# Splitting the expert token gather into two halves of experts and overlapping the second half with the first experts' matmuls, with tensor-engine warm-up matmuls before the gather

A Trainium2 kernel in raw Bass, reviewed for correctness before it was run.

## The reference

~~~python
import numpy as np
import jax
import jax.numpy as jnp
def _softmax(x, axis=-1):
    return jax.nn.softmax(x, axis=axis)
def _gelu(x):
    return jax.nn.gelu(x, approximate=True)
def _silu(x):
    return jax.nn.silu(x)
def _sigmoid(x):
    return jax.nn.sigmoid(x)
def _layernorm(x, axis=-1, eps=1e-05):
    m = jnp.mean(x, axis=axis, keepdims=True)
    v = jnp.var(x, axis=axis, keepdims=True)
    return (x - m) / jnp.sqrt(v + eps)
def _scatter_add(tgt, idx, src, axis=0):
    return tgt.at[idx].add(src)
def _segment_sum(src, seg, n):
    return jax.ops.segment_sum(src, seg, n)
kernel_name = 'mk_macaron_d1_jaxref_r8_591c04'
def setup_inputs(seed: int=0):
    np.random.seed(seed)
    _w = jnp.asarray
    def _L0_attn_setup():
        import math
        import jax, jax.numpy as jnp
        import numpy as np
        PI = math.pi
        PHI = (1 + math.sqrt(5)) / 2
        B, T, D, H = (4, 128, 128, 16)
        DH = D // H
        def _chamber_beta_init(n_heads, layer_depth=0.5):
            lo = layer_depth * 0.5
            hi = 0.5 + layer_depth * 0.5
            frac = np.arange(n_heads) / max(n_heads - 1, 1)
            depth = lo + frac * (hi - lo)
            return (0.5 + 0.2 * (1.0 - 2.0 * depth)).astype(np.float32)
        key = jax.random.key(seed)
        ks = jax.random.split(key, 10)
        s = 0.02
        x = jax.random.normal(ks[0], (B, T, D), dtype=jnp.float32)
        Wa = jax.random.normal(ks[1], (D, H), jnp.float32) * s
        ba = jnp.zeros((H,), jnp.float32)
        We = jax.random.normal(ks[2], (D, H), jnp.float32) * s
        be = jnp.zeros((H,), jnp.float32)
        Wi = jax.random.normal(ks[3], (D, D), jnp.float32) * s
        Wo = jax.random.normal(ks[4], (D, D), jnp.float32) * s
        Wv = jax.random.normal(ks[5], (D, D), jnp.float32) * s
        Wout = jax.random.normal(ks[6], (D, D), jnp.float32) * s
        chi = jnp.ones((H,), jnp.float32)
        beta_p = jnp.asarray(_chamber_beta_init(H))
        iv_p = jnp.full((H,), 0.5, jnp.float32)
        ov_p = jnp.full((H,), 0.5, jnp.float32)
        return {'x': x, 'Wa': Wa, 'ba': ba, 'We': We, 'be': be, 'Wi': Wi, 'Wo': Wo, 'Wv': Wv, 'Wout': Wout, 'chi': chi, 'beta_p': beta_p, 'iv_p': iv_p, 'ov_p': ov_p}
    _L0_attn_in = _L0_attn_setup()
    def _L0_ffn_setup():
        import jax, jax.numpy as jnp
        import numpy as np
        B, S, D = (4, 512, 128)
        E, I = (8, 256)
        CAPACITY = 2
        K = max(1, int(S / E * CAPACITY))
        key = jax.random.key(seed)
        k1, k2, k3, k4, k5 = jax.random.split(key, 5)
        x = jax.random.normal(k1, (B, S, D), dtype=jnp.float32)
        gate_w = jax.random.normal(k2, (D, E), dtype=jnp.float32) * 0.006
        Wg = jax.random.normal(k3, (E, D, I), dtype=jnp.float32) * 0.02
        Wu = jax.random.normal(k4, (E, D, I), dtype=jnp.float32) * 0.02
        Wd = jax.random.normal(k5, (E, I, D), dtype=jnp.float32) * 0.02
        return {'x': x, 'gate_w': gate_w, 'Wg': Wg, 'Wu': Wu, 'Wd': Wd}
    _L0_ffn_in = _L0_ffn_setup()
    _d = {'L0_attn_x': _L0_attn_in['x'], 'L0_attn_Wa': _L0_attn_in['Wa'], 'L0_attn_ba': _L0_attn_in['ba'], 'L0_attn_We': _L0_attn_in['We'], 'L0_attn_be': _L0_attn_in['be'], 'L0_attn_Wi': _L0_attn_in['Wi'], 'L0_attn_Wo': _L0_attn_in['Wo'], 'L0_attn_Wv': _L0_attn_in['Wv'], 'L0_attn_Wout': _L0_attn_in['Wout'], 'L0_attn_chi': _L0_attn_in['chi'], 'L0_attn_beta_p': _L0_attn_in['beta_p'], 'L0_attn_iv_p': _L0_attn_in['iv_p'], 'L0_attn_ov_p': _L0_attn_in['ov_p'], 'L0_ffn_gate_w': _L0_ffn_in['gate_w'], 'L0_ffn_Wg': _L0_ffn_in['Wg'], 'L0_ffn_Wu': _L0_ffn_in['Wu'], 'L0_ffn_Wd': _L0_ffn_in['Wd']}
    _x0 = _d['L0_attn_x']
    _d['L0_attn_x'] = jax.random.normal(jax.random.fold_in(jax.random.key(seed), 1), (4, 512, 128), dtype=_x0.dtype)
    del _x0
    return _d
def reference(L0_attn_x, L0_attn_Wa, L0_attn_ba, L0_attn_We, L0_attn_be, L0_attn_Wi, L0_attn_Wo, L0_attn_Wv, L0_attn_Wout, L0_attn_chi, L0_attn_beta_p, L0_attn_iv_p, L0_attn_ov_p, L0_ffn_gate_w, L0_ffn_Wg, L0_ffn_Wu, L0_ffn_Wd):
    def _L0_attn_ref(x, Wa, ba, We, be, Wi, Wo, Wv, Wout, chi, beta_p, iv_p, ov_p):
        import math
        import jax, jax.numpy as jnp
        import numpy as np
        PI = math.pi
        PHI = (1 + math.sqrt(5)) / 2
        B, T, D, H = (4, 128, 128, 16)
        DH = D // H
        def _chamber_beta_init(n_heads, layer_depth=0.5):
            lo = layer_depth * 0.5
            hi = 0.5 + layer_depth * 0.5
            frac = np.arange(n_heads) / max(n_heads - 1, 1)
            depth = lo + frac * (hi - lo)
            return (0.5 + 0.2 * (1.0 - 2.0 * depth)).astype(np.float32)
        Bb, Tt, Dd = x.shape
        Hh = Wa.shape[1]
        dh = Dd // Hh
        scale = math.sqrt(dh)
        aperture = jax.nn.sigmoid(x @ Wa + ba)
        expression = jax.nn.sigmoid(x @ We + be)
        inner = (x @ Wi).reshape(Bb, Tt, Hh, dh).transpose(0, 2, 1, 3)
        outer = (x @ Wo).reshape(Bb, Tt, Hh, dh).transpose(0, 2, 1, 3)
        alignment = jnp.einsum('bhqd,bhkd->bhqk', inner, outer) / scale
        attn_align = jax.nn.softmax(alignment, axis=-1)
        attn = attn_align * aperture.transpose(0, 2, 1)[..., :, None] * expression.transpose(0, 2, 1)[..., None, :]
        attn = attn / (attn.sum(axis=-1, keepdims=True) + 1e-08)
        v = (x @ Wv).reshape(Bb, Tt, Hh, dh).transpose(0, 2, 1, 3)
        converged = jnp.einsum('bhqk,bhkd->bhqd', attn, v)
        beta = jax.nn.sigmoid(beta_p)[None, :, None, None]
        iv = jax.nn.sigmoid(iv_p)[None, :, None, None]
        ov = jax.nn.sigmoid(ov_p)[None, :, None, None]
        angle = PI * beta
        ca, sa = (jnp.cos(angle), jnp.sin(angle))
        x_in = converged * iv
        half = dh // 2
        xr, xi = (x_in[..., :half], x_in[..., half:])
        chambered = jnp.concatenate([xr * ca - xi * sa, xr * sa + xi * ca], axis=-1) * ov
        rotated = chambered * jnp.tanh(chi)[None, :, None, None]
        combined = rotated.transpose(0, 2, 1, 3).reshape(Bb, Tt, Dd)
        return combined @ Wout
    def _L0_ffn_ref(x, gate_w, Wg, Wu, Wd):
        import jax, jax.numpy as jnp
        import numpy as np
        B, S, D = (4, 512, 128)
        E, I = (8, 256)
        CAPACITY = 2
        K = max(1, int(S / E * CAPACITY))
        logits = jnp.einsum('bsd,de->bse', x, gate_w)
        affinity = jax.nn.softmax(logits, axis=-1)
        affinity_T = jnp.transpose(affinity, (0, 2, 1))
        gating, index = jax.lax.top_k(affinity_T, K)
        b_idx = jnp.arange(x.shape[0])[:, None, None]
        x_sel = x[b_idx, index]
        g = jnp.einsum('bekd,edi->beki', x_sel, Wg)
        u = jnp.einsum('bekd,edi->beki', x_sel, Wu)
        h = jax.nn.silu(g) * u
        out = jnp.einsum('beki,eid->bekd', h, Wd)
        contrib = out * gating[..., None]
        x_out = jnp.zeros_like(x).at[b_idx, index].add(contrib)
        return x_out
    x = L0_attn_x
    x = x + 0.5 * _L0_ffn_ref(_layernorm(x, axis=-1), L0_ffn_gate_w, L0_ffn_Wg, L0_ffn_Wu, L0_ffn_Wd)
    x = x + _L0_attn_ref(_layernorm(x, axis=-1), L0_attn_Wa, L0_attn_ba, L0_attn_We, L0_attn_be, L0_attn_Wi, L0_attn_Wo, L0_attn_Wv, L0_attn_Wout, L0_attn_chi, L0_attn_beta_p, L0_attn_iv_p, L0_attn_ov_p)
    x = x + 0.5 * _L0_ffn_ref(_layernorm(x, axis=-1), L0_ffn_gate_w, L0_ffn_Wg, L0_ffn_Wu, L0_ffn_Wd)
    return x
_drawn_inputs = setup_inputs
def setup_inputs(seed=0):
    import zlib
    import numpy as np
    out = dict(_drawn_inputs(seed))
    spreads = {'L0_attn_ba': (0.0, 2.0),
     'L0_attn_be': (0.0, 0.8),
     'L0_attn_chi': (1.0, 0.6),
     'L0_attn_iv_p': (0.5, 0.6),
     'L0_attn_ov_p': (0.5, 0.6)}
    factors = {'L0_attn_Wa': 64.0,
     'L0_attn_We': 8.0,
     'L0_attn_Wi': 8.0,
     'L0_attn_Wo': 8.0,
     'L0_attn_Wv': 8.0,
     'L0_attn_Wout': 8.0,
     'L0_attn_beta_p': 8.0,
     'L0_ffn_gate_w': 8.0,
     'L0_ffn_Wg': 8.0,
     'L0_ffn_Wu': 8.0,
     'L0_ffn_Wd': 8.0}
    for name, (base, spread) in spreads.items():
        noise = np.random.default_rng([zlib.crc32(name.encode()), seed]).standard_normal(out[name].shape)
        drawn = base * np.exp(spread * noise) if base else spread * noise
        out[name] = jnp.asarray(drawn.astype(out[name].dtype))
    for name, factor in factors.items():
        out[name] = (out[name] * factor).astype(out[name].dtype)
    return out
~~~

## The kernel before

This version passed the check below.

Parts that the change does not touch are left out, as marked.

~~~python
import math
from contextlib import ExitStack
import concourse.bass as bass
from concourse import mybir
P = 128
F32 = mybir.dt.float32
F32R = mybir.dt.float32r
F16 = mybir.dt.float16
BF16 = mybir.dt.bfloat16
U32 = mybir.dt.uint32
I32 = mybir.dt.int32
ALU = mybir.AluOpType
ACT = mybir.ActivationFunctionType
AX = mybir.AxisListType
LOWEST = -3.0e38
LN_EPS = 1e-5
SUM_EPS = 1e-8
class Steps:
    def __init__(self, eng, sem, turn=0, per=0):
        self.eng, self.sem, self.before, self.n, self.per = eng, sem, turn * per, 0, per
    def did(self, ins):
        self.n += 1
# ... lines 23 to 27 left out
def macaron_block(nc, x_in, Wa, ba, We, be, Wi, Wo, Wv, Wout, chi, beta_p, iv_p, ov_p, gate_w, Wg, Wu, Wd, out):
    B, S, D = x_in.shape
    H = Wa.shape[1]
    DH = D // H
    E, _, I = Wg.shape
    K = max(1, int(S / E * 2))
    C = S // P
    CL = C // 2
    T = B * C
    BE = B * E
    MI = I // P
    G = 4
    HG = H // G
    PARTS = 4
    ROWS = PARTS * DH
    TILE = P // 2
    MAX_ROW = TILE - 1
    PAIRS = HG // 2
    VW = 32
    SCORE_SCALE = 1.0 / math.sqrt(DH)
    assert D == P and K == P and S == 512 and DH == 8 and H == 16 and MI == 2 and E == 8 and BE == 32
    with ExitStack() as ctx:
        def sb(name, shape, dt=F32):
            return ctx.enter_context(nc.sbuf_tensor(name, shape, dt))
        def sem(name):
            return ctx.enter_context(nc.semaphore(name))
# ... lines 54 to 139 left out
        parts_dram = nc.dram_tensor("parts_dram", [2, B, H, DH, PARTS, S], F32, kind="Internal").ap()
        k_rows_dram = nc.dram_tensor("k_rows_dram", [TILE - ROWS, G * PAIRS * S], F32, kind="Internal").ap()
        ps = ctx.enter_context(nc.psum_tensor("ps", [P, 8, 512], F32))
# ... lines 143 to 197 left out
        RING = 3
# ... lines 199 to 201 left out
            (heads_turned, 2), (heads_normed, 1)]
        MAX_UNITS = HG * C
        EXP_UNITS = C * HG
        STACK_DMAS = 2 * 2 * 16
        def ring_bank(step, u):
            return (MAX_UNITS * step + u) % RING
        def max_unit(u):
            return u // HG, (u + 1) % HG
        def ring_wait(n, step, u, first_step):
            return n * MAX_UNITS + (u + 1 + (RING - 1 if step == first_step and u == 0 else 0))
        TURN_BANK, OUT_BANK = (0, 0, 0, 4), (1, 1, 1, 5)
        HEADS_AT, TURN_AT = 3, 4
        NORM_AT = 9
        def after(i, o, per, more=0):
            return i * (2 * per) + (per * o + more)
        def pick_bank(n):
            return 2 + 2 * (n % 3)
        block = ctx.enter_context(nc.Block())
        @block.sync
        def _(sp):
            for b in range(B):
                sp.dma_start(x[:, b * C:(b + 1) * C, :], x_in[b].rearrange("(c p) d -> p c d", p=P)).then_inc(x_loaded[b], 16)
            sp.dma_start(gate_sb[:], gate_w).then_inc(gate_loaded, 16)
            def load_expert(l, e, u):
                sp.dma_start(w_gu[:, u:u + 1, 0, :], Wg.rearrange("e d i -> d e i")[:, bass.ds(e, 1), :]).then_inc(expert_loaded[l][u], 16)
                sp.dma_start(w_gu[:, u:u + 1, 1, :], Wu.rearrange("e d i -> d e i")[:, bass.ds(e, 1), :]).then_inc(expert_loaded[l][u], 16)
                sp.dma_start(wd_sb[:, u:u + 1], Wd.rearrange("e (m p) d -> p e m d", p=P)[:, bass.ds(e, 1)]).then_inc(expert_loaded[l][u], 16)
            load_expert(0, 0, 0)
            load_expert(0, 1, 1)
            for dst, src in ((wi_sb[:], Wi), (wo_sb[:], Wo), (wvae_sb[:, 0:D], Wv), (wvae_sb[:, D:D + H], Wa),
                             (wvae_sb[:, D + H:], We), (wout_sb[:], Wout),
                             (bias_row[:, D:D + H], ba.rearrange("(a h) -> a h", a=1).broadcast_to([P, H])),
                             (bias_row[:, D + H:], be.rearrange("(a h) -> a h", a=1).broadcast_to([P, H]))):
                sp.dma_start(dst, src).then_inc(attn_weights_loaded, 16)
            for n, param in enumerate((beta_p, iv_p, ov_p, chi)):
                each_row = param.rearrange("(h r a) -> h r a", r=1, a=1).broadcast_to([H, DH, 1])
                sp.dma_start(head_params[:, n:n + 1], each_row).then_inc(attn_weights_loaded, 16)
            sp.wait_ge(consts_made, 7)
            quarter_rows = k_rows_dram.rearrange("r (q n t) -> (r q) n t", q=4, t=S // 2)
            sp.dma_start(quarter_rows, zeros[:].bitcast(F32).unsqueeze(1).broadcast_to([P, 4, S // 2])).then_inc(k_rows_stored, 16)
            sp.wait_ge(k_rows_stored, 16)
            sp.wait_ge(ones_row_made, 1)
            sp.dma_start(k_rows_dram[TILE - ROWS - 1:TILE - ROWS].rearrange("r (a t) -> r a t", t=64),
                         ones_row[:].unsqueeze(1).broadcast_to([1, G * PAIRS * S // 64, 64])).then_inc(k_rows_stored, 16)
            def load_experts(l):
                with sp.Fori(1, E // 2) as i:
                    for u in range(2):
                        sp.wait_ge(down_done[l], 2 * i + (u - 1))
                        load_expert(l, 2 * i + u, u)
            load_experts(0)
            def store_parts(b):
                for half, (parts, ready, stored) in enumerate(((part_hi, qk_hi_ready, hi_stored), (part_lo, qk_lo_ready, lo_stored))):
                    for qk in range(2):
                        blocks = parts_dram[qk, b].rearrange("h d (m n) t -> m n (h d) t", m=2)
                        sp.wait_ge(ready, 2 * b + qk + 1)
                        twice = blocks[half] if qk == 0 else blocks[:, half]
                        sp.dma_start(twice.rearrange("n r t -> r n t"),
                                     parts[:, b % 2, qk, :].bitcast(F32).unsqueeze(1).broadcast_to([P, 2, S])).then_inc(stored[b % 2][qk], 16)
            def load_stacks(b, g):
                for qk, stack in enumerate((q_stack, k_stack)):
# ... lines 262 to 309 left out
        def _(pool):
# ... lines 311 to 326 left out
            nc.gpsimd.iota(row_i[:, 0:1], pattern=[[0, 1]], base=0, channel_multiplier=1).then_inc(consts_made, 1)
            nc.gpsimd.memset(zeros[:], 0.0).then_inc(consts_made, 1)
            nc.gpsimd.iota(facts[:, :, :, :, 0], pattern=[[0, C], [0, BE]], base=0, channel_multiplier=1,
                           allow_small_or_imprecise_dtypes=True).then_inc(consts_made, 1)
# ... lines 331 to 337 left out
            def halves(l):
                for b in range(B):
                    t = slice(b * C, (b + 1) * C)
                    pool.wait_ge(xn_ready[2 * l], C * (b + 1))
                    nc.gpsimd.tensor_copy(xn_hi[:, t], xn[:, t]).then_inc(pool_halves[l], 1)
                    pool.wait_ge(pool_halves[l], b + 1)
                    nc.gpsimd.tensor_tensor(xn_lo[:, t], xn[:, t], xn_hi[:, t], ALU.subtract).then_inc(halves_ready[l], 1)
            def affinity_parts(l):
                parts = facts[:].rearrange("p (h cl) b e w -> p cl h (b e) w", cl=CL)
# ... lines 347 to 351 left out
                for n in range(3):
                    for cl in range(CL):
                        last = nc.gpsimd.tensor_copy(parts[:, cl, :, :, 2 + n], sources[n][:, cl])
                        last.then_inc(pool_facts[l] if n < 2 else facts_ready[l], 1)
                    if n < 2:
                        done += CL
# ... lines 358 to 379 left out
            def extend_values(b):
                for g in range(G):
                    if not isinstance(b, int):
                        pool.wait_ge(probs_used, b * (C * G) + (C * (g - G) + 2 * C))
                    heads = slice(g * HG, (g + 1) * HG)
                    ex = expression[:, bass.ds(b * C, C), heads].unsqueeze(3)
                    v = vae[:, bass.ds(b * C, C), g * HG * DH:(g + 1) * HG * DH].rearrange("p c (j d) -> p c j d", d=DH)
                    nc.gpsimd.tensor_tensor(v_ext[:, g, :, :, 0:DH], v, ex.broadcast_to([P, C, HG, DH]), ALU.mult).then_inc(values_ready, 1)
                    nc.gpsimd.tensor_copy(v_ext[:, g, :, :, DH:DH + 1], ex).then_inc(values_ready, 1)
            extend_values(0)
            with pool.Fori(1, B) as b:
                extend_values(b)
            halves(1)
# ... lines 393 to 395 left out
        def _(act):
            def root(n, b):
                t = slice(b * C, (b + 1) * C)
                act.wait_ge(var_ready[n], C * (b + 1))
                nc.scalar.activation(std[:, t], mean_var[:, t, 1], ACT.Sqrt, bias=norm_eps[:]).then_inc(std_ready[n], 1)
            def copy_xnT(n, b):
                act.wait_ge(xn_turned[n], b + 1)
                nc.scalar.copy(xnT[:, b, :], ps[:, b, :]).then_inc(xnT_ready[n], 1)
            def rotation():
                act.wait_ge(attn_weights_loaded, 16 * 12)
                nc.scalar.activation(hp[:, 0:3], head_params[:, 0:3], ACT.Exp, scale=-1.0).then_inc(act_rot, 1)
                nc.scalar.activation(hp[:, 3:4], head_params[:, 3:4], ACT.Tanh).then_inc(act_rot, 1)
                act.wait_ge(rot_ready, 1)
                nc.scalar.activation(hp[:, 10:12], hp[:, 8:10], ACT.Sin).then_inc(act_rot, 1)
            def round_weights(l, i, o):
                u = o % 2
                act.wait_ge(expert_loaded[l][u], 48 * i + 48 * (o // 2) + 48)
                if o > 1:
                    act.wait_ge(gate_up_done[l], after(i, o, 2 * MI, -2 * MI))
                nc.scalar.copy(w_hi[:, u].rearrange("p k i -> p (k i)"), w_gu[:, u].rearrange("p k i -> p (k i)")).then_inc(w_hi_ready[l], 1)
            def route(l):
                act.wait_ge(shifted_ready[l], 1)
                nc.scalar.activation(expo[:], shifted[:], ACT.Exp).then_inc(exp_ready[l], 1)
                if l == 0:
                    rotation()
                round_weights(l, 0, 0)
                round_weights(l, 0, 1)
                for n in range(2 * B):
                    b, first = n // 2, 4 * (n % 2)
                    act.wait_ge(gathered[l], n + 1)
                    for k, picked in enumerate((picked_hi, picked_lo)):
                        nc.scalar.copy(picked[:, first:first + 4, b, :],
                                       ps[:, pick_bank(n) + k, :].rearrange("p (e s) -> p e s", e=4)).then_inc(picked_ready[l], 1)
            def experts(l):
                def silus(i, o):
                    for m in range(MI):
                        act.wait_ge(gate_up_done[l], after(i, o, 2 * MI, 2 * m + 1))
                        act.wait_ge(hidden_ready[l], after(i, o, MI, m + 1))
                        nc.scalar.activation(silu[:, m, :], ps[:, 4 + 2 * m, :], ACT.Silu).then_inc(silu_ready[l], 1)
                def copy_down(i, o):
                    act.wait_ge(down_done[l], after(i, o, 1, 1))
                    nc.scalar.copy(down_out[:], ps[:, 6, :]).then_inc(down_copied[l], 1)
                silus(0, 0)
                with act.Fori(0, E // 2 - 1) as i:
                    for o in (1, 2):
                        copy_down(i, o - 1)
                        silus(i, o)
                        round_weights(l, i, o + 1)
                copy_down(0, E - 2)
                silus(0, E - 1)
                copy_down(0, E - 1)
                for b in range(B):
                    act.wait_ge(scattered[l], b + 1)
                    nc.scalar.mul(moeT[:, b, :], ps[:, b, :], 0.5).then_inc(moeT_ready[l], 1)
            act.wait_ge(eps_made, 1)
            root(0, 0)
            for b in range(B):
                if b < B - 1:
                    root(0, b + 1)
# ... lines 455 to 457 left out
            def copy_qk_hi(b):
                for qk in range(2):
                    act.wait_ge(qk_projected, 2 * b + qk + 1)
                    if b >= 2:
                        act.wait_ge(hi_stored[b % 2][qk], 16 * (b // 2))
                    nc.scalar.copy(part_hi[:, b % 2, qk, :], ps[:, 4 + qk, :]).then_inc(qk_hi_ready, 1)
            def copy_max_rows(n, slot):
                act.wait_ge(max_turned, n + 1)
                nc.scalar.copy(max_rows[:, slot, :], ps[0:HG * C, 7, 0:P]).then_inc(max_rows_ready, 1)
            root(1, 0)
            copy_xnT(1, 0)
# ... lines 469 to 478 left out
            copy_max_rows(0, 0)
            act.wait_ge(vae_ready, T // 2)
            nc.scalar.activation(gate_exp, vae[:, :, D:], ACT.Exp, scale=-1.0).then_inc(gate_exp_ready, 1)
            def copy_heads(n, slot):
                act.wait_ge(probs_used, n * C + 2 * C)
                act.wait_ge(heads_turned, n + 1)
                nc.scalar.copy(heads_out[:, slot, :], ps[:, 6, :]).then_inc(heads_copied, 1)
            def attend(b, step, has_before, has_next):
                n, g = b * G + step, step % G
                for u in range(EXP_UNITS):
                    act.wait_ge(scores_ready, n * EXP_UNITS + (u + 2))
                    if u % HG == 0:
                        act.wait_ge(probs_used, n * C + (u // HG + 1))
                    nc.scalar.activation(probs[:, u // HG, u % HG, :], ps[:, RING + ring_bank(step, u), :],
                                         ACT.Exp, scale=SCORE_SCALE).then_inc(probs_ready, 1)
# ... lines 494 to 514 left out
        def _(dve):
# ... lines 516 to 530 left out
            def rotation_angles(steps):
# ... lines 532 to 548 left out
                steps.settle()
                nc.vector.tensor_scalar(hp[:, 9:10], hp[:, 7:8], math.pi / 2, None, ALU.add).then_inc(rot_ready, 1)
            def rotation_rows(steps):
                steps.did(nc.vector.tensor_tensor(hp[:, 12:13], hp[:, 5:6], hp[:, 6:7], ALU.mult))
# ... lines 553 to 563 left out
                nc.vector.scalar_tensor_tensor(out=w_rot[:], in0=ps[:, 7, 0:D], scalar=hp[:, 14:15], in1=w_rot[:],
                                               op0=ALU.mult, op1=ALU.add).then_inc(rot_ready, 1)
            def route(l):
                steps = Steps(dve, dve_route[l])
# ... lines 568 to 571 left out
                steps.settle()
                nc.vector.tensor_tensor(sh, logits, top[:].unsqueeze(2).broadcast_to([P, T, E]), ALU.subtract).then_inc(shifted_ready[l], 1)
                dve.wait_ge(exp_ready[l], 1)
                steps.did(nc.vector.tensor_reduce(total[:], ex, AX.X, ALU.add))
                steps.settle()
                steps.did(nc.vector.reciprocal(rtotal[:], total[:]))
                steps.settle()
                nc.vector.tensor_tensor(af, ex, rtotal[:].unsqueeze(2).broadcast_to([P, T, E]), ALU.mult).then_inc(affinity_ready[l], 1)
                if l == 0:
                    rot_steps = Steps(dve, dve_rot)
# ... lines 582 to 585 left out
                for r in range(K // 8):
                    now, then, eight = work[:, r % 2, :], work[:, (r + 1) % 2, :], slice(8 * r, 8 * r + 8)
                    steps.did(nc.vector.max(out=values[:, eight], in_=now))
                    steps.settle()
                    if r < K // 8 - 1:
                        steps.did(nc.vector.match_replace(out=then, in_to_replace=values[:, eight], in_values=now, imm_value=LOWEST))
                        steps.settle()
                steps.did(nc.vector.tensor_copy(flipped[:], values[BE:2 * BE, ::-1]))
                steps.settle()
                steps.did(nc.vector.tensor_tensor(flipped[:], flipped[:], values[0:BE, :], ALU.max))
                steps.settle()
                steps.did(nc.vector.tensor_reduce(threshold[:], flipped[:], AX.X, ALU.min))
                steps.settle()
                nc.vector.tensor_copy(threshold_row[:], threshold[:].broadcast_to([BE, P])).then_inc(threshold_ready[l], 1)
                if l == 0:
                    rotation_rows(rot_steps)
                dve.wait_ge(threshold_turned[l], 1)
                aff = affinity[:].rearrange("p cl h b e -> p cl h (b e)")
                for kind, op in enumerate((ALU.is_gt, ALU.is_equal)):
                    for h in range(2):
                        nc.vector.tensor_tensor(marks[:, kind, CL * h:CL * h + CL], aff[:, :, h],
                                                ps[:, 6, 0:BE].unsqueeze(1).broadcast_to([P, CL, BE]), op).then_inc(marks_ready[l], 1)
                dve.wait_ge(marks_counted[l], 1)
                before = ps[:, 0, 0:2 * (C + 1) * BE].rearrange("p (k c r) -> p k c r", k=2, c=C + 1)
                left = equals_left[:].unsqueeze(1).broadcast_to([P, C, BE])
                steps.did(nc.vector.tensor_scalar(equals_left[:], before[:, 0, C], -1.0, float(K), ALU.mult, ALU.add))
                steps.settle()
                steps.did(nc.vector.tensor_tensor(equal_taken[:], before[:, 1, 0:C], left, ALU.is_lt))
                steps.did(nc.vector.tensor_tensor(equals_before[:], before[:, 1, 0:C], left, ALU.min))
                steps.settle()
                steps.did(nc.vector.tensor_tensor(equal_taken[:], equal_taken[:], marks[:, 1], ALU.mult))
                steps.did(nc.vector.tensor_tensor(slot_before[:], before[:, 0, 0:C], equals_before[:], ALU.add))
                steps.settle()
                steps.did(nc.vector.tensor_tensor(taken[:], equal_taken[:], marks[:, 0], ALU.add))
                steps.settle()
                nc.vector.scalar_tensor_tensor(out=slot[:], in0=slot_before[:], scalar=1.0, in1=taken[:],
                                               op0=ALU.add, op1=ALU.mult).then_inc(slot_ready[l], 1)
                dve.wait_ge(slot_ready[l], 1)
                for b in range(B):
                    for c in range(C):
                        nc.vector.tensor_tensor(pick[:, b, c], slot_row[:].unsqueeze(1).broadcast_to([P, E, K]),
                                                slot[:, c, b * E:(b + 1) * E].unsqueeze(2).broadcast_to([P, E, K]),
                                                ALU.is_equal).then_inc(pick_ready[l], 1)
                dve.wait_ge(facts_gathered[l], 1)
                facts_by_slot = ps[:, 1, 0:5 * BE].rearrange("p (r w) -> p r w", w=5)
                nc.vector.tensor_reduce(indexT[:].rearrange("p b e -> p (b e)"), facts_by_slot[:, :, 0:2], AX.X, ALU.add).then_inc(slot_facts_ready[l], 1)
                nc.vector.tensor_reduce(gateT[:].rearrange("p b e -> p (b e)"), facts_by_slot[:, :, 2:5], AX.X, ALU.add).then_inc(slot_facts_ready[l], 1)
            def experts(l):
                def make_place(i, o):
                    u = o % 2
                    dve.wait_ge(scatter_done[l], after(i, o, 1, 1))
                    for b in range(B):
                        nc.vector.tensor_scalar(place[:, u, b, :], token_row[:], indexT[:, b, bass.ds(2 * i + o, 1)], None,
                                                ALU.is_equal).then_inc(place_ready[l], 1)
                def gate_times_up(i, o):
                    u = o % 2
                    for m in range(MI):
                        dve.wait_ge(silu_ready[l], after(i, o, MI, m + 1))
                        dve.wait_ge(gate_up_done[l], after(i, o, 2 * MI, 2 * m + 2))
                        nc.vector.tensor_tensor(hidden[:, u, m, :], silu[:, m, :], ps[:, 5 - m, :], ALU.mult).then_inc(hidden_ready[l], 1)
                def weigh(i, o, before=True):
                    u = o % 2
                    dve.wait_ge(down_turned[l], after(i, o, 1, 1))
                    if before:
                        dve.wait_ge(scatter_ready[l], after(i, o, 2))
                    nc.vector.tensor_tensor(weighted[:], ps[:, 7, :].rearrange("p (b d) -> p b d", b=B),
                                            gateT[:, :, bass.ds(2 * i + o, 1)].broadcast_to([P, B, D]), ALU.mult).then_inc(weighted_ready[l], 1)
                    dve.wait_ge(weighted_ready[l], after(i, o, 1, 2))
                    dve.wait_ge(scatter_done[l], after(i, o, 1, 1))
                    nc.vector.tensor_copy(wy_hi[:, u], weighted[:]).then_inc(scatter_ready[l], 1)
                    dve.wait_ge(scatter_ready[l], after(i, o, 2, 1))
                    nc.vector.tensor_tensor(wy_lo[:, u], weighted[:], wy_hi[:, u].bitcast(F32), ALU.subtract).then_inc(scatter_ready[l], 1)
                gate_times_up(0, 0)
                dve.wait_ge(slot_facts_ready[l], 2)
                make_place(0, 0)
                gate_times_up(0, 1)
                weigh(0, 0, before=False)
                make_place(0, 1)
                with dve.Fori(0, E // 2 - 1) as i:
                    for o in (2, 3):
                        gate_times_up(i, o)
                        weigh(i, o - 1)
                        make_place(i, o)
                weigh(0, E - 1)
            def add_moe(l, b):
                dve.wait_ge(moe_turned[l], b + 1)
                xs = x[:, b * C:(b + 1) * C, :].rearrange("p c d -> p (c d)")
                nc.vector.tensor_tensor(xs, xs, ps[:, 4 + b, :], ALU.add).then_inc(x_added[l], 1)
            def take_max(n, step, u):
                g = step % G
                qt, j = max_unit(u)
                dve.wait_ge(max_scores_ready, n * MAX_UNITS + (u + 1))
                col = 2 * (j % 2) + j // 2
                nc.vector.tensor_reduce(neg_max[:, g, col, qt:qt + 1], ps[:, ring_bank(step, u), :], AX.X, ALU.max, negate=True).then_inc(max_taken, 1)
            def take_maxima(n, units):
                for u in units:
# ... lines 682 to 698 left out
            def add_bias(b):
                for w in range(2):
                    n = 2 * b + w
                    dve.wait_ge(vae_projected, n + 1)
                    nc.vector.tensor_tensor(vae[:, 2 * n:2 * n + 2, :], ps[:, 6 + w, 0:2 * (D + 2 * H)].rearrange("p (t f) -> p t f", t=2),
                                            bias_row[:].unsqueeze(1).broadcast_to([P, 2, D + 2 * H]), ALU.add).then_inc(vae_ready, 1)
            steps = Steps(dve, dve_norm[1])
            add_moe(0, 0)
# ... lines 707 to 726 left out
            dve.wait_ge(gate_exp_ready, 1)
            nc.vector.tensor_scalar(gate_one, gate_exp, 1.0, None, ALU.add).then_inc(gate_one_ready, 1)
            dve.wait_ge(gate_one_ready, 1)
            nc.vector.reciprocal(expression[:], gate_one[:, :, H:]).then_inc(gates_ready, 1)
# ... lines 731 to 770 left out
            def add_attention(b):
                dve.wait_ge(attention_out, b + 1)
                xs = x[:, b * C:(b + 1) * C, :].rearrange("p c d -> p (c d)")
                nc.vector.tensor_tensor(xs, xs, ps[:, OUT_BANK[b], :], ALU.add).then_inc(x_attended, 1)
                dve.wait_ge(x_attended, b + 1)
                norm_stats(2, b, norm_steps)
# ... lines 777 to 796 left out
            for b in range(B):
                add_moe(1, b)
        @block.tensor
        def _(pe):
            def chunk(c):
                return slice(c * P, (c + 1) * P)
            def turn_xn(n, b):
                for c in range(C):
                    pe.wait_ge(xn_ready[n], C * b + c + 1)
                    last = nc.tensor.transpose(ps[:, b, chunk(c)], xn[:, C * b + c, :], ident[:])
                last.then_inc(xn_turned[n], 1)
            def logits(l, b):
                pe.wait_ge(xnT_ready[2 * l], b + 1)
                for c in range(C):
                    col = ((c % CL * 2 + c // CL) * B + b) * E
                    last = nc.tensor.matmul(ps[:, 4, col:col + E], xnT[:, b, chunk(c)], gate_sb[:], start=True, stop=True)
                last.then_inc(logits_ready[l], 1)
            def route(l):
                pe.wait_ge(affinity_ready[l], 1)
                for cl in range(CL):
                    last = nc.tensor.transpose(ps[0:2 * BE, 5, chunk(cl)], affinity[:, cl].rearrange("p h b e -> p (h b e)"), ident[:])
                last.then_inc(affinity_turned[l], 1)
                if l == 0:
                    pe.wait_ge(swap_ready, 2)
                    pe.wait_ge(attn_weights_loaded, 16 * 12)
                    nc.tensor.matmul(ps[:, 7, 0:D], swap_rows[:], wout_sb[:], start=True, stop=True).then_inc(wout_swapped, 1)
                pe.wait_ge(threshold_ready[l], 1)
                nc.tensor.transpose(ps[:, 6, 0:BE], threshold_row[:], ident[0:BE, 0:BE]).then_inc(threshold_turned[l], 1)
                pe.wait_ge(consts_made, 7)
                pe.wait_ge(marks_ready[l], 4)
                before = ps[:, 0, 0:2 * (C + 1) * BE].rearrange("p (k c r) -> p k c r", k=2, c=C + 1)
                nc.tensor.matmul(before[:, :, 0:1], earlier[:], marks[:, :, 0:1], start=True, stop=True, skip_group_check=True)
                nc.tensor.matmul(before[:, :, 1:C + 1], ones[:], marks[:], start=True, stop=False, skip_group_check=True)
                nc.tensor.matmul(before[:, :, 1:C], earlier[:], marks[:, :, 1:C], start=False, stop=False, skip_group_check=True)
                for lag in range(2, C + 1):
                    last = nc.tensor.matmul(before[:, :, lag:C + 1], ones[:], marks[:, :, 0:C + 1 - lag], start=False, stop=lag == C, skip_group_check=True)
                last.then_inc(marks_counted[l], 1)
                if l == 0:
                    pe.wait_ge(rot_ready, 2)
                for b in range(B):
                    pe.wait_ge(halves_ready[l], b + 1)
                    if b == 0:
                        pe.wait_ge(facts_ready[l], CL)
                    for hf in range(2):
                        n = 2 * b + hf
                        if n >= 3:
                            pe.wait_ge(picked_ready[l], 2 * (n - 2))
                        for c in range(C):
                            pe.wait_ge(pick_ready[l], C * b + c + 1)
                            for k, half in enumerate((xn_hi, xn_lo)):
                                last = nc.tensor.matmul(ps[:, pick_bank(n) + k, :], half[:, C * b + c, :], pick[:, b, c, 4 * hf:4 * hf + 4, :],
                                                        start=(c == 0), stop=(c == C - 1))
                        last.then_inc(gathered[l], 1)
                    for e in range(E):
                        col = 5 * (b * E + e)
                        for c in range(C):
                            last = nc.tensor.matmul(ps[:, 1, col:col + 5], pick[:, b, c, e, :], facts[:, c, b, e, :], start=(c == 0), stop=(c == C - 1))
                last.then_inc(facts_gathered[l], 1)
            def experts(l):
                pe.wait_ge(picked_ready[l], 4 * B)
                def gate_up(i, o):
                    u = o % 2
                    pe.wait_ge(w_lo_ready[l], after(i, o, 1, 1))
                    tokens_hi, tokens_lo = (a[:, bass.ds(2 * i + o, 1)].rearrange("p e b s -> p (e b s)") for a in (picked_hi, picked_lo))
                    def product(bank, k, cols):
                        nc.tensor.matmul(ps[:, bank, :], w_hi[:, u, k, cols], tokens_hi, start=True, stop=False)
                        nc.tensor.matmul(ps[:, bank, :], w_hi[:, u, k, cols], tokens_lo, start=False, stop=False)
                        nc.tensor.matmul(ps[:, bank, :], w_lo[:, u, k, cols], tokens_hi, start=False, stop=True).then_inc(gate_up_done[l], 1)
                    for m in range(MI):
                        cols = slice(m * P, (m + 1) * P)
                        if m == 1 and o > 0:
                            pe.wait_ge(down_copied[l], after(i, o, 1))
                        product(4 + 2 * m, 0, cols)
                        if m == 1:
                            pe.wait_ge(silu_ready[l], after(i, o, MI, 1))
                        product(5 - m, 1, cols)
                def down(i, o):
                    u = o % 2
                    pe.wait_ge(hidden_ready[l], after(i, o, MI, 2 * MI))
                    for m in range(MI):
                        last = nc.tensor.matmul(ps[:, 6, :], wd_sb[:, u, m, :], hidden[:, u, m, :], start=(m == 0), stop=(m == MI - 1))
                    last.then_inc(down_done[l], 1)
                def turn_down(i, o):
                    pe.wait_ge(down_copied[l], after(i, o, 1, 1))
                    pe.wait_ge(weighted_ready[l], after(i, o, 1, 1))
                    for b in range(B):
                        last = nc.tensor.transpose(ps[:, 7, chunk(b)], down_out[:, chunk(b)], ident[:])
                    last.then_inc(down_turned[l], 1)
                def scatter(i, o, final):
                    u = o % 2
                    pe.wait_ge(place_ready[l], after(i, o, B, B))
                    pe.wait_ge(scatter_ready[l], after(i, o, 2, 2))
                    for b in range(B):
                        nc.tensor.matmul(ps[:, b, :], wy_hi[:, u, b, :], place[:, u, b, :], start=False, stop=False, skip_group_check=True)
                        last = nc.tensor.matmul(ps[:, b, :], wy_lo[:, u, b, :], place[:, u, b, :], start=False, stop=final, skip_group_check=True)
                        if final:
                            last.then_inc(scattered[l], 1)
                    if not final:
                        last.then_inc(scatter_done[l], 1)
                gate_up(0, 0)
                pe.wait_ge(slot_facts_ready[l], 2)
                for b in range(B):
                    nc.tensor.matmul(ps[:, b, :], zeros[:, 0:P], zeros[:], start=True, stop=True)
                down(0, 0)
                gate_up(0, 1)
                turn_down(0, 0)
                with pe.Fori(0, E // 2 - 1) as i:
                    for o in (1, 2):
                        down(i, o)
                        gate_up(i, o + 1)
                        turn_down(i, o)
                        scatter(i, o - 1, False)
                down(0, E - 1)
                turn_down(0, E - 1)
                scatter(0, E - 2, False)
                scatter(0, E - 1, True)
                pe.wait_ge(weighted_ready[l], E + 1)
                for b in range(B):
                    pe.wait_ge(moeT_ready[l], b + 1)
                    for c in range(C):
                        last = nc.tensor.transpose(ps[:, 4 + b, chunk(c)], moeT[:, b, chunk(c)], ident[:])
                    last.then_inc(moe_turned[l], 1)
            pe.wait_ge(ident_made, 1)
# ... lines 920 to 927 left out
            def project_qk(b):
                pe.wait_ge(xnT_ready[1], b + 1)
                if b == 0:
                    pe.wait_ge(x_added[0], 2)
                for qk, w in enumerate((wi_sb, wo_sb)):
                    if b > 0:
                        pe.wait_ge(qk_lo_ready, 2 * (b - 1) + qk + 1)
                    nc.tensor.matmul(ps[:, 4 + qk, :], w[:], xnT[:, b, :], start=True, stop=True).then_inc(qk_projected, 1)
            def project_vae(b):
                pe.wait_ge(xnT_ready[1], b + 1)
# ... lines 938 to 965 left out
            def turn_max(n, g, normed):
# ... lines 967 to 969 left out
                of_heads = neg_max[:, g].rearrange("p h c -> p (h c)")
                nc.tensor.transpose(ps[0:HG * C, 7, 0:P], of_heads, ident[:]).then_inc(max_turned, 1)
            def scores(n, step, u):
                g, c, j = step % G, u // HG, u % HG
# ... lines 974 to 986 left out
            def turn_heads(n, g, rows):
# ... lines 988 to 992 left out
                last.then_inc(heads_turned, 1)
            def attend(b, step, first=False, last_batch=False):
                g, n = step % G, b * G + step
                pe.wait_ge(max_rows_loaded[g], (b + step // G) * 32 + 32)
# ... lines 997 to 1072 left out
_INS = ["L0_attn_x", "L0_attn_Wa", "L0_attn_ba", "L0_attn_We", "L0_attn_be", "L0_attn_Wi", "L0_attn_Wo", "L0_attn_Wv",
        "L0_attn_Wout", "L0_attn_chi", "L0_attn_beta_p", "L0_attn_iv_p", "L0_attn_ov_p", "L0_ffn_gate_w", "L0_ffn_Wg",
        "L0_ffn_Wu", "L0_ffn_Wd"]
_OUTS = [((4, 512, 128), "float32")]
def kernel(**inputs):
# ... lines 1078 to 1083 left out
    for name in _INS:
        a = _np.ascontiguousarray(inputs[name])
        arrays[f"in_{name}_dram"] = a
        args.append(nc.dram_tensor(f"in_{name}_dram", a.shape, _mybir.dt.from_np(a.dtype), kind="ExternalInput").ap())
    for i, (shape, dtype) in enumerate(_OUTS):
        dt = _mybir.dt.from_np(_np.dtype(dtype))
        args.append(nc.dram_tensor(f"out_{i}_dram", shape, dt, kind="ExternalOutput").ap())
# ... lines 1091 to 1095 left out
~~~

## The change

The routing stage gathered tokens for all eight experts before any expert could start. The new version gathers experts 0–3 for all batches first and starts the expert pipeline on them. It then slips the picks, gathers, copies and slot facts of experts 4–7 between the first two experts' gate/up and down products. PSUM pairs are reassigned through `pick_banks`, and the scalar engine's first loop trip is peeled to place the extra copies. Eight zero matmuls keep the tensor engine busy while the first picks are made.

~~~diff
--- before.py
+++ after.py
@@ -213,10 +213,14 @@
         HEADS_AT, TURN_AT = 3, 4
         NORM_AT = 9
         def after(i, o, per, more=0):
             return i * (2 * per) + (per * o + more)
-        def pick_bank(n):
-            return 2 + 2 * (n % 3)
+        EH = E // 2
+        WARM_UP = 8
+        def pick_banks(b, hf):
+            if hf == 0:
+                return ((2, 3), (4, 5), (6, 7))[b % 3]
+            return ((2, 3), (0, 7))[b % 2]
         block = ctx.enter_context(nc.Block())
         @block.sync
         def _(sp):
             for b in range(B):
@@ -419,14 +423,15 @@
                 if l == 0:
                     rotation()
                 round_weights(l, 0, 0)
                 round_weights(l, 0, 1)
-                for n in range(2 * B):
-                    b, first = n // 2, 4 * (n % 2)
-                    act.wait_ge(gathered[l], n + 1)
-                    for k, picked in enumerate((picked_hi, picked_lo)):
-                        nc.scalar.copy(picked[:, first:first + 4, b, :],
-                                       ps[:, pick_bank(n) + k, :].rearrange("p (e s) -> p e s", e=4)).then_inc(picked_ready[l], 1)
+                for b in range(B):
+                    copy_picked(l, b, 0)
+            def copy_picked(l, b, hf):
+                act.wait_ge(gathered[l], B * hf + b + 1)
+                for bank, picked in zip(pick_banks(b, hf), (picked_hi, picked_lo)):
+                    nc.scalar.copy(picked[:, EH * hf:EH * hf + EH, b, :],
+                                   ps[:, bank, :].rearrange("p (e s) -> p e s", e=EH)).then_inc(picked_ready[l], 1)
             def experts(l):
                 def silus(i, o):
                     for m in range(MI):
                         act.wait_ge(gate_up_done[l], after(i, o, 2 * MI, 2 * m + 1))
@@ -435,9 +440,19 @@
                 def copy_down(i, o):
                     act.wait_ge(down_done[l], after(i, o, 1, 1))
                     nc.scalar.copy(down_out[:], ps[:, 6, :]).then_inc(down_copied[l], 1)
                 silus(0, 0)
-                with act.Fori(0, E // 2 - 1) as i:
+                copy_picked(l, 0, 1)
+                copy_down(0, 0)
+                copy_picked(l, 1, 1)
+                silus(0, 1)
+                copy_picked(l, 2, 1)
+                copy_picked(l, 3, 1)
+                round_weights(l, 0, 2)
+                copy_down(0, 1)
+                silus(0, 2)
+                round_weights(l, 0, 3)
+                with act.Fori(1, E // 2 - 1) as i:
                     for o in (1, 2):
                         copy_down(i, o - 1)
                         silus(i, o)
                         round_weights(l, i, o + 1)
@@ -621,16 +636,21 @@
                 nc.vector.scalar_tensor_tensor(out=slot[:], in0=slot_before[:], scalar=1.0, in1=taken[:],
                                                op0=ALU.add, op1=ALU.mult).then_inc(slot_ready[l], 1)
                 dve.wait_ge(slot_ready[l], 1)
                 for b in range(B):
-                    for c in range(C):
-                        nc.vector.tensor_tensor(pick[:, b, c], slot_row[:].unsqueeze(1).broadcast_to([P, E, K]),
-                                                slot[:, c, b * E:(b + 1) * E].unsqueeze(2).broadcast_to([P, E, K]),
-                                                ALU.is_equal).then_inc(pick_ready[l], 1)
-                dve.wait_ge(facts_gathered[l], 1)
-                facts_by_slot = ps[:, 1, 0:5 * BE].rearrange("p (r w) -> p r w", w=5)
-                nc.vector.tensor_reduce(indexT[:].rearrange("p b e -> p (b e)"), facts_by_slot[:, :, 0:2], AX.X, ALU.add).then_inc(slot_facts_ready[l], 1)
-                nc.vector.tensor_reduce(gateT[:].rearrange("p b e -> p (b e)"), facts_by_slot[:, :, 2:5], AX.X, ALU.add).then_inc(slot_facts_ready[l], 1)
+                    make_picks(l, b, 0)
+            def make_picks(l, b, hf):
+                at, of_slots = slice(EH * hf, EH * hf + EH), slice(b * E + EH * hf, b * E + EH * hf + EH)
+                for c in range(C):
+                    nc.vector.tensor_tensor(pick[:, b, c, at], slot_row[:].unsqueeze(1).broadcast_to([P, EH, K]),
+                                            slot[:, c, of_slots].unsqueeze(2).broadcast_to([P, EH, K]),
+                                            ALU.is_equal).then_inc(pick_ready[l], 1)
+            def read_facts(l, hf):
+                dve.wait_ge(facts_gathered[l], hf + 1)
+                by_slot = ps[:, 1, 0:5 * BE].rearrange("p (b e w) -> p b e w", b=B, w=5)
+                at = slice(EH * hf, EH * hf + EH)
+                nc.vector.tensor_reduce(indexT[:, :, at], by_slot[:, :, at, 0:2], AX.X, ALU.add).then_inc(slot_facts_ready[l], 1)
+                nc.vector.tensor_reduce(gateT[:, :, at], by_slot[:, :, at, 2:5], AX.X, ALU.add).then_inc(slot_facts_ready[l], 1)
             def experts(l):
                 def make_place(i, o):
                     u = o % 2
                     dve.wait_ge(scatter_done[l], after(i, o, 1, 1))
@@ -654,12 +674,18 @@
                     dve.wait_ge(scatter_done[l], after(i, o, 1, 1))
                     nc.vector.tensor_copy(wy_hi[:, u], weighted[:]).then_inc(scatter_ready[l], 1)
                     dve.wait_ge(scatter_ready[l], after(i, o, 2, 1))
                     nc.vector.tensor_tensor(wy_lo[:, u], weighted[:], wy_hi[:, u].bitcast(F32), ALU.subtract).then_inc(scatter_ready[l], 1)
+                make_picks(l, 0, 1)
+                read_facts(l, 0)
+                make_picks(l, 1, 1)
                 gate_times_up(0, 0)
                 dve.wait_ge(slot_facts_ready[l], 2)
                 make_place(0, 0)
+                make_picks(l, 2, 1)
                 gate_times_up(0, 1)
+                make_picks(l, 3, 1)
+                read_facts(l, 1)
                 weigh(0, 0, before=False)
                 make_place(0, 1)
                 with dve.Fori(0, E // 2 - 1) as i:
                     for o in (2, 3):
@@ -832,29 +858,35 @@
                     last = nc.tensor.matmul(before[:, :, lag:C + 1], ones[:], marks[:, :, 0:C + 1 - lag], start=False, stop=lag == C, skip_group_check=True)
                 last.then_inc(marks_counted[l], 1)
                 if l == 0:
                     pe.wait_ge(rot_ready, 2)
+                for _ in range(WARM_UP):
+                    nc.tensor.matmul(ps[:, 2, :], zeros[:, 0:P], zeros[:], start=True, stop=True)
+                pe.wait_ge(facts_ready[l], CL)
                 for b in range(B):
                     pe.wait_ge(halves_ready[l], b + 1)
-                    if b == 0:
-                        pe.wait_ge(facts_ready[l], CL)
-                    for hf in range(2):
-                        n = 2 * b + hf
-                        if n >= 3:
-                            pe.wait_ge(picked_ready[l], 2 * (n - 2))
-                        for c in range(C):
-                            pe.wait_ge(pick_ready[l], C * b + c + 1)
-                            for k, half in enumerate((xn_hi, xn_lo)):
-                                last = nc.tensor.matmul(ps[:, pick_bank(n) + k, :], half[:, C * b + c, :], pick[:, b, c, 4 * hf:4 * hf + 4, :],
-                                                        start=(c == 0), stop=(c == C - 1))
-                        last.then_inc(gathered[l], 1)
-                    for e in range(E):
-                        col = 5 * (b * E + e)
-                        for c in range(C):
-                            last = nc.tensor.matmul(ps[:, 1, col:col + 5], pick[:, b, c, e, :], facts[:, c, b, e, :], start=(c == 0), stop=(c == C - 1))
-                last.then_inc(facts_gathered[l], 1)
+                    gather(l, b, 0)
+            def gather(l, b, hf):
+                if hf == 0 and b == 3:
+                    pe.wait_ge(picked_ready[l], 2)
+                if hf == 1:
+                    pe.wait_ge(picked_ready[l], 2 * B + 2 * max(b - 1, 0))
+                for c in range(C):
+                    pe.wait_ge(pick_ready[l], B * C * hf + C * b + c + 1)
+                    for bank, half in zip(pick_banks(b, hf), (xn_hi, xn_lo)):
+                        last = nc.tensor.matmul(ps[:, bank, :], half[:, C * b + c, :], pick[:, b, c, EH * hf:EH * hf + EH, :],
+                                                start=(c == 0), stop=(c == C - 1))
+                last.then_inc(gathered[l], 1)
+                if hf == 1 and b == 0:
+                    pe.wait_ge(slot_facts_ready[l], 2)
+                for e in range(EH * hf, EH * hf + EH):
+                    col = 5 * (b * E + e)
+                    for c in range(C):
+                        last = nc.tensor.matmul(ps[:, 1, col:col + 5], pick[:, b, c, e, :], facts[:, c, b, e, :], start=(c == 0), stop=(c == C - 1))
+                if b == B - 1:
+                    last.then_inc(facts_gathered[l], 1)
             def experts(l):
-                pe.wait_ge(picked_ready[l], 4 * B)
+                pe.wait_ge(picked_ready[l], 2 * B)
                 def gate_up(i, o):
                     u = o % 2
                     pe.wait_ge(w_lo_ready[l], after(i, o, 1, 1))
                     tokens_hi, tokens_lo = (a[:, bass.ds(2 * i + o, 1)].rearrange("p e b s -> p (e b s)") for a in (picked_hi, picked_lo))
@@ -893,13 +925,18 @@
                             last.then_inc(scattered[l], 1)
                     if not final:
                         last.then_inc(scatter_done[l], 1)
                 gate_up(0, 0)
-                pe.wait_ge(slot_facts_ready[l], 2)
+                gather(l, 0, 1)
+                down(0, 0)
+                gather(l, 1, 1)
+                gate_up(0, 1)
+                gather(l, 2, 1)
+                gather(l, 3, 1)
+                pe.wait_ge(slot_facts_ready[l], 4)
+                pe.wait_ge(picked_ready[l], 4 * B)
                 for b in range(B):
                     nc.tensor.matmul(ps[:, b, :], zeros[:, 0:P], zeros[:], start=True, stop=True)
-                down(0, 0)
-                gate_up(0, 1)
                 turn_down(0, 0)
                 with pe.Fori(0, E // 2 - 1) as i:
                     for o in (1, 2):
                         down(i, o)
~~~

## The check

The check is the build for the chip, then a run in the instruction-level simulator with its race detector on. The run must end, and the outputs must be finite and agree with the reference within bounds. The ways it can end:

A. it passes
B. a data race: two accesses to the same memory (SBUF, PSUM or DRAM) that nothing orders, a PSUM bank conflict among them
C. a semaphore race: a wait that different increments can meet, or an increment or clear that is not ordered with a wait and can change what the wait sees
D. deadlock or hang: instructions wait on each other for ever, whether the build finds the cycle, the simulator stops, or the run times out
E. NaN or inf turns up in an output or on the way
F. wrong values: finite, but they differ from the reference by more than the check allows
G. a read of memory that was never written or still holds another tile's data, or an access out of bounds
H. the build refuses the kernel: no space, an operand or instruction that the hardware rules do not allow, or a check of the builder such as low-precision accumulation
I. the chip stops the program with an error

## The review, before the run

**Second-half PSUM banks (riskiest).** `pick_banks(b, 1)` gives (2,3), (0,7), (2,3), (0,7).
- Batch 0 reuses (2,3) from first-half batch 3. It waits `picked_ready` ≥ 8, which is all four first-half copies at two increments each.
- Batch 1 takes 0 and 7. Bank 7 was last read by first-half batch 2 (count 6, below the 8 waited). Bank 0 was last read by the vector engine through `before`. Those reads settle before `slot`, and `pick_ready` is only incremented after that.
- Batch 2 waits for 10 and batch 3 for 12, exactly the copies of second-half batches 0 and 1.
- Gate/up and down use only banks 4, 5 and 6, so nothing interleaved collides.
- Zeroing banks 0–3 and `turn_down` into bank 7 follow `pe.wait_ge(picked_ready[l], 4 * B)`. That is 16, and there are 4·2·2 copies.

**First half.** Batches use (2,3), (4,5), (6,7), (2,3), and batch 3 waits for 2. `experts` waits for 8 before banks 4–6 are reused. It reads only experts 0–3 until the wait for 16.

**Bank 1 (facts).** `facts_gathered` goes to 1 and then 2, on batch 3 of each half, and `read_facts` waits `hf + 1`. The second-half fact matmuls wait `slot_facts_ready` ≥ 2, so their `start=True` cannot meet the vector engine's first read. Zeroing waits for 4. Each five-column group stops before the next one starts.

**Counts.**
- `pick_ready`: 16 in `route` and 16 in `experts`. The wait is `B * C * hf + C * b + c + 1`, and `make_picks` runs in that order.
- `gathered`: 8 increments against waits `B * hf + b + 1`.
- Each of these semaphores is incremented by one engine only.

**Deadlock trace.**
- Tensor: gate_up 0, gather 0, down 0, gather 1, gate_up 1, gathers 2 and 3, waits, zeroing, turn_down.
- Scalar: silus 0, copy 0, copy_down 0, copy 1, silus 1, copies 2 and 3, round_weights 2.
- Vector: picks 0, facts 0, picks 1, hidden 0, place 0, picks 2, hidden 1, picks 3, facts 1, weigh 0.
- gate_up 1 needs `down_copied` ≥ 1, and copy_down 0 precedes silus 1. Gather 3 needs copy 1, which comes earlier on the scalar engine, and picks 3, which need only gate_up 1. Facts 1 precedes weigh 0, which waits on `down_turned`. No cycle appears.

**Peeled scalar trip.** The old i = 0 trip was copy_down 0, silus 1, round 2, copy_down 1, silus 2, round 3. The new straight code keeps that order around the copies, and `act.Fori(1, E // 2 - 1)` continues with i = 1, 2. `round_weights(l, 1, 2)` still waits for 144 loads.

**Same-engine read after write.** No explicit vector wait for `slot_facts_ready` ≥ 4 precedes the later `make_place` and `weigh` reads of columns 4–7. `weigh(0, 0)` waits on `down_turned`, and the tensor engine raises it only after its own wait for 4. The order is therefore transitive.

**Moved zeroing.** It still precedes every scatter on the same engine. No `start=True` matmul touches banks 0–3 afterwards.

**Warm-up.** `zeros` is covered by `consts_made` ≥ 7. Bank 2's earlier reader was the `xnT` copy, which `logits` waited for. The first gather overwrites with `start`.

**SBUF lifetimes.** `pick`, `xn_hi`, `xn_lo` and `facts` now live into the early expert stage. In the code shown, their next writers belong to the next routing pass. `picked` and `pick` halves are disjoint slices.

**Shapes and numerics.** `by_slot[:, :, at, 0:2]` is [P,4,4,2] into [P,4,4]. The column formula `5 * (b * E + e)` matches the rearrange. The arithmetic is unchanged.

**Least trust.** The transitive cover for second-half `indexT`/`gateT`, and the longer life of `pick` if an elided declaration aliased it with an expert buffer. Nothing shown suggests such an alias.

A 88%, B 4%, C 1%, D 2%, E 1%, F 2%, G 1%, H 1%, I 0%.

Forecast: A

## The result

The version passed the check. It also gave the right result on a Trainium2 chip.

## Why

The second half of the gather moved into the expert stage, so the first question is which PSUM bank is free when. The orders below are read from the code; the runs show only that they hold together. No variant with a wait removed was run, so every slip below is marked not run.

**Second-half gather banks.** `pick_banks(b, 1)` gives (2,3), (0,7), (2,3), (0,7). The tensor engine waits `picked_ready` ≥ `2 * B + 2 * max(b - 1, 0)`, which is 8, 8, 10, 12. The scalar engine adds two per batch in the order 0 to 3 of each half. So 10 means second-half batch 0 has left (2,3), and 12 means batch 1 has left (0,7). With a constant 8 for all four, these two reuses would rest on the `down_copied` and `silu_ready` waits inside `gate_up(0, 1)`, which the scalar engine meets after copies 0 and 1 (not run). Gate/up and down use banks 4, 5 and 6 only, so the gathers between them touch nothing of theirs.

**Bank 1.** `make_picks(l, 0, 1)` stands before `read_facts(l, 0)` on the vector engine. `pick_ready` can therefore release the second-half fact matmuls before the first read of bank 1 is done. The line `pe.wait_ge(slot_facts_ready[l], 2)` holds them back. The columns differ, but the bank is the same, and the Trainium skill's PSUM page says two engines on one bank and quadrant collide even at disjoint columns. Without that wait this would be a bank conflict (not run).

**Zeroing for the scatter.** The scatter accumulates with `start=False` in banks 0–3, and the gathers now write 0, 2 and 3 late. The zeroing matmuls were therefore moved behind `gather(l, 3, 1)`, with two waits.
- `slot_facts_ready` ≥ 4 covers `read_facts(l, 1)` on bank 1. The old value 2 would have let the zeroing overtake that read (not run).
- `picked_ready` ≥ 16 covers the last copies out of (2,3) and (0,7). It also protects bank 7 from `turn_down(0, 0)`, whose own waits name only `down_copied` and `weighted_ready`. The same wait makes experts 4–7 complete before the loop's first `gate_up` on them.

Had the zeroing stayed before the gathers, the scatter would have added onto gathered tokens (not run).

**Slot facts of experts 4–7.** No vector wait on `slot_facts_ready` ≥ 4 stands before their readers. `weigh(0, 0)` waits on `down_turned` ≥ 1. The tensor engine raises that in `turn_down(0, 0)`, which follows its own wait for 4, so the order is carried through the tensor engine.

**No circular wait.** In tensor order: `gate_up(0, 0)`, gather 0, `down(0, 0)`, gather 1, `gate_up(0, 1)`, gathers 2 and 3, the two waits.
- `gate_up(0, 1)` needs `down_copied` ≥ 1. On the scalar engine `copy_down(0, 0)` stands after copy 0 and before copy 1, so it needs no tensor step later than `down(0, 0)`.
- Its later `silu_ready` wait needs `silus(0, 1)`, which stands after copy 1 and so needs gather 1 and the first product of `gate_up(0, 1)`, but no later gather. Had copy 2 stood before `silus(0, 1)`, scalar would wait for gather 2, which stands after `gate_up(0, 1)` in tensor order, and `gate_up(0, 1)` would wait for the silu: a cycle (not run).
- On the vector engine, picks 3 and `read_facts(l, 1)` stand before `weigh(0, 0)`, which waits for `turn_down(0, 0)`. In the other order the tensor engine would wait for those picks while the vector engine waited for `down_turned` (not run).

**Peeled trip.** The straight scalar code keeps the old first trip's order, and the loop runs i = 1, 2 with unchanged `after` counts.

The evidence does not settle whether the warm-up matmuls or the overlap make the kernel faster; no timing was shown.

## On a chip

A simulator run fixes one timing and one starting state, while the Trainium skill's PSUM page says the written-bits on a chip stay as the previous kernel left them. In the matmuls printed, each group begins with `start=True`, and the scatter's `start=False` follows the zeroing on the same engine, so the printed code does not lean on that state. The right result on a Trainium2 chip agrees; it says nothing about speed.

## The review in hindsight

The forecast was right. A central step was counting `picked_ready` against the new bank table: "Batch 2 waits for 10 and batch 3 for 12, exactly the copies of second-half batches 0 and 1." The engine-by-engine order then ruled out a cycle, and the path through `down_turned` closed the missing vector wait.

There are two small flaws. The review says picks 3 "need only gate_up 1". They stand after `gate_times_up(0, 1)`, which also waits for `silu_ready`, so `silus(0, 1)` on the scalar engine belongs in the chain. That stands after copy 1, which needs no gather later than gather 1, so the conclusion is unchanged.

The review also speaks of "144 loads". 144 is the semaphore value: nine DMAs of 16, three for each of three experts in that slot.

## What to carry to other kernels

When a stage is split and its second part moves between later steps, list every bank the moved part uses, and give each reuse its own count of finished readers. Recheck old waits whose meaning has changed, such as one that used to mean "all facts read" and now means half. By the Trainium skill's PSUM page, a reader and a writer on two engines in one bank and quadrant need an order even when their columns differ. Then write the engines' new instruction orders side by side and follow each wait to an earlier line.
